# A change to a kernel

A Trainium2 kernel in raw Bass. Each change is traced through the code before it is run; then its result is given, and at the end why.

## The inputs

From the reference program:

~~~python
kernel_name = 'mk_prb_d1_jaxref_r8_fab4a4'
_drawn_inputs = setup_inputs
def setup_inputs(seed: int=0):
    np.random.seed(seed)
    _w = jnp.asarray
    def _L0_attn_setup():
        import jax, jax.numpy as jnp
        import numpy as np
        EPS = 1e-08
        GROUPS = 128
        def log_g(x):
            return jnp.where(x >= 0, jnp.log(jax.nn.relu(x) + 0.5 + EPS), -jax.nn.softplus(-x) + EPS)
        def grouped_linear(x, W):
            B, S, D = x.shape
            G = W.shape[0]
            xg = x.reshape(B, S, G, D // G)
            y = jnp.einsum('bsgi,goi->bsgo', xg, W)
            return y.reshape(B, S, -1)
        def parallel_scan_log(log_coeffs, log_values):
            a_star = jnp.cumsum(log_coeffs + EPS, axis=1)
            log_h0_plus_b_star = jax.lax.cumlogsumexp(log_values - a_star, axis=1)
            return jnp.exp(a_star + log_h0_plus_b_star)
        key = jax.random.key(seed)
        k_x, k_f, k_i, k_h = jax.random.split(key, 4)
        B, S, D, H = (4, 1024, 128, 128)
        din_g, dout_g = (D // GROUPS, H // GROUPS)
        fan_in = din_g
        bound = 1.0 / np.sqrt(fan_in)
        x_t = jax.random.normal(k_x, (B, S, D), dtype=jnp.float32)
        Wf = jax.random.uniform(k_f, (GROUPS, dout_g, din_g), jnp.float32, -bound, bound)
        Wi = jax.random.uniform(k_i, (GROUPS, dout_g, din_g), jnp.float32, -bound, bound)
        Wh = jax.random.uniform(k_h, (GROUPS, dout_g, din_g), jnp.float32, -bound, bound)
        return {'x_t': x_t, 'Wf': Wf, 'Wi': Wi, 'Wh': Wh}
    _L0_attn_in = _L0_attn_setup()
    def _L0_ffn_setup():
        import jax, jax.numpy as jnp
        import numpy as np
        TOP_K = 2
        key = jax.random.key(seed)
        ks = jax.random.split(key, 5)
        B, T, D, F, E = (4, 256, 128, 512, 8)
        s = 0.02
        return {'x': jax.random.normal(ks[0], (B, T, D), jnp.float32), 'gate_w': jax.random.normal(ks[1], (D, E), jnp.float32) * s, 'w1': jax.random.normal(ks[2], (E, D, F), jnp.float32) * s, 'w3': jax.random.normal(ks[3], (E, D, F), jnp.float32) * s, 'w2': jax.random.normal(ks[4], (E, F, D), jnp.float32) * s}
    _L0_ffn_in = _L0_ffn_setup()
    _d = {'L0_attn_x_t': _L0_attn_in['x_t'], 'L0_attn_Wf': _L0_attn_in['Wf'], 'L0_attn_Wi': _L0_attn_in['Wi'], 'L0_attn_Wh': _L0_attn_in['Wh'], 'L0_ffn_gate_w': _L0_ffn_in['gate_w'], 'L0_ffn_w1': _L0_ffn_in['w1'], 'L0_ffn_w3': _L0_ffn_in['w3'], 'L0_ffn_w2': _L0_ffn_in['w2']}
    _x0 = _d['L0_attn_x_t']
    _d['L0_attn_x_t'] = jax.random.normal(jax.random.fold_in(jax.random.key(seed), 1), (8, 256, 128), dtype=_x0.dtype)
    del _x0
    return _d
def setup_inputs(seed=0):
    import zlib
    import numpy as np
    out = dict(_drawn_inputs(seed))
    spreads = {}
    factors = {'L0_ffn_gate_w': 8.0,
     'L0_ffn_w1': 8.0,
     'L0_ffn_w3': 8.0,
     'L0_ffn_w2': 8.0,
     'L0_attn_Wf': 6.197,
     'L0_attn_Wi': 5.353}
    for name, (base, spread) in spreads.items():
        noise = np.random.default_rng([zlib.crc32(name.encode()), seed]).standard_normal(out[name].shape)
        drawn = base * np.exp(spread * noise) if base else spread * noise
        out[name] = jnp.asarray(drawn.astype(out[name].dtype))
    for name, factor in factors.items():
        out[name] = (out[name] * factor).astype(out[name].dtype)
    return out
~~~

## The kernel

This version passes the check below. Parts that the changes do not touch are left out, as marked.

~~~python
from contextlib import ExitStack
import concourse.bass as bass
from concourse import mybir
ALU = mybir.AluOpType
ACT = mybir.ActivationFunctionType
AX = mybir.AxisListType
F32 = mybir.dt.float32
F16 = mybir.dt.float16
BF16 = mybir.dt.bfloat16
I32 = mybir.dt.int32
F32R = mybir.dt.float32r
P = 128
TOP_K = 2
LN_EPS = 1e-5
EPS = 1e-8
# ... lines 16 to 21 stand in the diff
    B, S, D = x.shape
    E, _, F = w1.shape
    T = B * S
    NT = T // P
    FC = F // P
# ... lines 27 to 36 stand in the diff
            return ctx.enter_context(nc.sbuf_tensor(name, shape, dt))
# ... lines 38 to 47 stand in the diff
        ident = sb("ident", [P, P])
        before = sb("before", [P, P], BF16)
        ones = sb("ones", [P, P], BF16)
        expert_worth = sb("expert_worth", [P, E])
        block_edge = sb("block_edge", [P, NT])
        block_no = sb("block_no", [P, NB])
        slot_no = sb("slot_no", [P, P], F16)
        token_no1 = sb("token_no1", [P, NT])
# ... lines 56 to 62 stand in the diff
        root = sb("root", [P, NT])
        newton = sb("newton", [P, NT])
        rstd = sb("rstd", [P, NT])
        logits = sb("logits", [P, TOP_K, NT, E])
        hits = sb("hits", [P, NT, E])
        worth = sb("worth", [P, NT, E])
        best_worth = sb("best_worth", [P, NT])
        is_choice = sb("is_choice", [P, TOP_K, NT, E])
# ... lines 71 to 77 stand in the diff
        count = sb("count", [P, E])
        over_edge = sb("over_edge", [P, E, NT])
# ... lines 80 to 85 left out
        slot = sb("slot", [P, NSET])
        slot_i = sb("slot_i", [P, NSET], I32)
# ... lines 88 to 96 stand in the diff
        index = sb("index", [P, NB, 2], I32)
        passed = sb("passed", [1, NB, E])
# ... lines 99 to 123 stand in the diff
        consts_zero = sem("consts_zero")
        consts_ready = sem("consts_ready")
        minus_ready = sem("minus_ready")
        stats_ready = sem("stats_ready")
        moments_ready = sem("moments_ready")
        var_ready = sem("var_ready")
# ... lines 130 to 135 stand in the diff
        logits_ready = sem("logits_ready")
        routing_step = sem("routing_step")
        chosen_ready = sem("chosen_ready")
        counts_ready = sem("counts_ready")
        slot_ready = sem("slot_ready")
# ... lines 141 to 146 stand in the diff
        index_ready = sem("index_ready")
        expert_ready = sem("expert_ready")
        hi_ready = sem("hi_ready")
        lo_ready = sem("lo_ready")
        capped = sem("capped")
        exp_ready = sem("exp_ready")
        ln_ready = sem("ln_ready")
        hid_ready = sem("hid_ready")
        softplus_ready = sem("softplus_ready")
        diff_ready = sem("diff_ready")
        update_ready = sem("update_ready")
# ... lines 158 to 161 left out
        gathered = [sem(f"gathered{j}") for j in range(LOOP)]
        xgT_ps_ready = sem("xgT_ps_ready")
        xg_hi_ready = sem("xg_hi_ready")
        xg_lo_ready = sem("xg_lo_ready")
        gate_done = sem("gate_done")
        up_done = sem("up_done")
        silu_ready = sem("silu_ready")
        hb_ready = sem("hb_ready")
# ... lines 170 to 172 left out
        y_ps_ready = sem("y_ps_ready")
        yb_ready = sem("yb_ready")
        scattered = [sem(f"scattered{j}") for j in range(LOOP)]
        y_back = [sem(f"y_back{q}") for q in range(4)]
        first_added = sem("first_added")
        out_ready = sem("out_ready")
        out_stored = sem("out_stored")
# ... lines 180 to 185 stand in the diff
            return c if g is None else g * LOOP + c
        def need(eng, what, g, c):
            if g is not None:
                eng.wait_ge(what, g * LOOP + (c + 1))
            elif c >= 0:
                eng.wait_ge(what, c + 1)
        def landed(eng, what, g, c):
            turns = c // LOOP + 1
            if g is not None:
                eng.wait_ge(what[c % LOOP], g * 16 + 16 * turns)
            elif c >= 0:
                eng.wait_ge(what[c % LOOP], 16 * turns)
        def run_blocks(eng, body, lead):
            for b in range(lead):
                body(None, b)
            with eng.Fori(0, B) as g:
                for c in range(lead, lead + LOOP):
                    body(g, c)
            for b in range(lead + B * LOOP, NB):
                body(None, b)
        @block.sync
        def _(sp):
            for q in range(4):
                sp.dma_start(xs[:, q * QT:(q + 1) * QT, :], x_rows[:, q * QT:(q + 1) * QT, :]).then_inc(x_in[q], 16)
            sp.dma_start(gate_sb[:, :], gate_w).then_inc(cols_in, 16)
            for n, src in enumerate((Wf, Wi, Wh)):
# ... lines 212 to 218 stand in the diff
                else:
# ... lines 220 to 225 stand in the diff
            for q in range(4):
                for k in range(TOP_K):
                    rows = slice(k * T + q * QT * P, k * T + (q + 1) * QT * P)
                    sp.dma_start(y_back_at[k][:, q * QT:(q + 1) * QT, :],
                                 y_rows[rows, :].rearrange("(t p) d -> p t d", p=P)).then_inc(y_back[q], 16)
            for q in range(4):
                sp.wait_ge(out_ready, q + 1)
                sp.dma_start(out_rows[:, q * QT:(q + 1) * QT, :], base[:, q * QT:(q + 1) * QT, :]
                             ).then_inc(out_stored, 16)
            sp.wait_ge(out_stored, 64)
        @block.gpsimd
        def _(pool):
            nc.gpsimd.memset(ident[:, :], 0.0).then_inc(consts_zero, 1)
            nc.gpsimd.memset(before[:, :], 1.0).then_inc(consts_zero, 1)
            nc.gpsimd.memset(keep_going[:, :, :], 1.0).then_inc(consts_zero, 1)
            nc.gpsimd.memset(ones[:, :], 1.0).then_inc(consts_ready, 1)
            pool.wait_ge(consts_zero, 3)
            nc.gpsimd.affine_select(out=ident[:, :], in_=ident[:, :], compare_op=ALU.not_equal, fill=1.0,
                                    base=0, pattern=[[-1, P]], channel_multiplier=1).then_inc(consts_ready, 1)
            nc.gpsimd.affine_select(out=before[:, :], in_=before[:, :], compare_op=ALU.is_gt, fill=0.0,
                                    base=0, pattern=[[1, P]], channel_multiplier=-1).then_inc(consts_ready, 1)
            nc.gpsimd.memset(keep_going[:, :, 0:1], 0.0).then_inc(consts_ready, 1)
            for tile, pattern, start, per_partition in (
                    (expert_worth[:, :], [[-1, E]], E, 0), (block_edge[:, :], [[P, NT]], 0, 0),
                    (block_no[:, :], [[1, NB]], 0, 0), (slot_no[:, :], [[1, P]], 0, 0),
                    (token_no1[:, :], [[P, NT]], 1, 1), (dump_row[:, :], [[P, NB]], TOP_K * T + 1, 1)):
                nc.gpsimd.iota(tile, pattern, base=start, channel_multiplier=per_partition,
# ... lines 253 to 272 stand in the diff
                need(pool, xgT_ps_ready, None, b - LOOP)
                nc.gpsimd.indirect_dma_start(
                    xg[:, j, :], None, xn_rows, bass.IndirectOffsetOnAxis(ap=index[:, b, 0:1], axis=0)
                ).then_inc(gathered[j], 16)
            def scatter(b):
                need(pool, yb_ready, None, b)
                nc.gpsimd.indirect_dma_start(
                    y_rows, bass.IndirectOffsetOnAxis(ap=index[:, b, 1:2], axis=0), yb[:, b % LOOP, :], None
                ).then_inc(scattered[b % LOOP], 16)
            pool.wait_ge(index_ready, 1)
            pool.wait_ge(xn_stored, 16)
            for b in range(LOOP):
                gather(b)
            pool.wait_ge(index_ready, 2)
            for b in range(NB):
                if b + LOOP < NB:
                    gather(b + LOOP)
                if b >= 2:
                    scatter(b - 2)
            scatter(NB - 2)
            scatter(NB - 1)
        @block.scalar
        def _(act):
# ... lines 296 to 333 stand in the diff
                nc.scalar.activation(xg_hi[:, c % 2, :], xgT_ps, ACT.Copy).then_inc(xg_hi_ready, 1)
            def gate(g, c):
                need(act, gate_done, g, c)
                need(act, hb_ready, g, c - 2)
                nc.scalar.activation(silu[:, c % 2, :], gate_ps[c % 2][:, :], ACT.Silu).then_inc(silu_ready, 1)
            def hT_high(g, c):
# ... lines 340 to 363 stand in the diff
                for t in range(h * HT, (h + 1) * HT):
                    if t % QT == 0:
                        dve.wait_ge(x_in[t // QT], 16)
                    nc.vector.bn_stats(stats[:, t, :], xs[:, t, :]).then_inc(stats_ready, 1)
            def moments_of(h):
                for t in range(h * HT, (h + 1) * HT):
                    dve.wait_ge(stats_ready, t + 1)
                    nc.vector.bn_aggr(moments[:, t, :], stats[:, t, :]).then_inc(moments_ready, 1)
                dve.wait_ge(moments_ready, (h + 1) * HT)
                nc.vector.tensor_scalar(var[:, h * HT:(h + 1) * HT], moments[:, h * HT:(h + 1) * HT, 1], LN_EPS,
                                        None, ALU.add).then_inc(var_ready, 1)
            def normalised(h):
                at = slice(h * HT, (h + 1) * HT)
                dve.wait_ge(root_ready, h + 1)
                nc.vector.reciprocal(rstd[:, at], root[:, at]).then_inc(rstd_step, 1)
                dve.wait_ge(rstd_step, 4 * h + 1)
                nc.vector.tensor_tensor(newton[:, at], rstd[:, at], rstd[:, at], ALU.mult).then_inc(rstd_step, 1)
                dve.wait_ge(rstd_step, 4 * h + 2)
                nc.vector.scalar_tensor_tensor(out=newton[:, at], in0=var[:, at], scalar=-0.5, in1=newton[:, at],
                                               op0=ALU.mult, op1=ALU.mult).then_inc(rstd_step, 1)
                dve.wait_ge(rstd_step, 4 * h + 3)
# ... lines 385 to 392 stand in the diff
            moments_of(0)
            stats_of(1)
# ... lines 395 to 400 stand in the diff
            dve.wait_ge(logits_ready, 4)
            nc.vector.tensor_copy(flat(logits[:, 0, :, :]), logits_ps).then_inc(routing_step, 1)
            dve.wait_ge(routing_step, 1)
            for k in range(TOP_K):
                nc.vector.tensor_reduce(top_logit[:, k, :], logits[:, k, :, :], AX.X, ALU.max
                                        ).then_inc(routing_step, 1)
                dve.wait_ge(routing_step, 6 * k + 2)
                nc.vector.tensor_tensor(hits[:, :, :], logits[:, k, :, :], bcast(top_logit[:, k, :], [[1, NT], [0, E]]),
                                        ALU.is_equal).then_inc(routing_step, 1)
                dve.wait_ge(routing_step, 6 * k + 3)
                nc.vector.tensor_tensor(worth[:, :, :], hits[:, :, :], bcast(expert_worth[:, :], [[0, NT], [1, E]]),
                                        ALU.mult).then_inc(routing_step, 1)
                dve.wait_ge(routing_step, 6 * k + 4)
                nc.vector.tensor_reduce(best_worth[:, :], worth[:, :, :], AX.X, ALU.max).then_inc(routing_step, 1)
                dve.wait_ge(routing_step, 6 * k + 5)
                nc.vector.tensor_tensor(is_choice[:, k, :, :], worth[:, :, :],
                                        bcast(best_worth[:, :], [[1, NT], [0, E]]), ALU.is_equal
                                        ).then_inc(routing_step, 1)
                dve.wait_ge(routing_step, 6 * k + 6)
                if k == 0:
                    nc.vector.scalar_tensor_tensor(out=flat(logits[:, 1, :, :]), in0=flat(is_choice[:, 0, :, :]),
                                                   scalar=MASKED, in1=flat(logits[:, 0, :, :]), op0=ALU.mult,
                                                   op1=ALU.add).then_inc(routing_step, 1)
                    dve.wait_ge(routing_step, 7)
# ... lines 425 to 430 stand in the diff
            dve.wait_ge(routing_step, 13)
            nc.vector.tensor_tensor(over_edge[:, :, :], bcast(count[:, :], [[1, E], [0, NT]]),
                                    bcast(block_edge[:, :], [[0, E], [1, NT]]), ALU.is_gt).then_inc(routing_step, 1)
            dve.wait_ge(routing_step, 15)
            nc.vector.tensor_reduce(blocks[:, :], over_edge[:, :, :], AX.X, ALU.add).then_inc(routing_step, 1)
            dve.wait_ge(routing_step, 16)
            nc.vector.tensor_tensor_scan(blocks_end[:, :], ones[:, 0:E], blocks[:, :], 0.0, ALU.mult, ALU.add).then_inc(routing_step, 1)
            dve.wait_ge(routing_step, 17)
            nc.vector.tensor_tensor(first_block[:, :], blocks_end[:, :], blocks[:, :], ALU.subtract).then_inc(routing_step, 1)
            dve.wait_ge(routing_step, 18)
            nc.vector.tensor_scalar(run_add[:, :, 0], first_block[:, :], float(P), None, ALU.mult).then_inc(routing_step, 1)
# ... lines 442 to 447 left out
            nc.vector.tensor_tensor(slot_of[:, :, :], earlier_ps.rearrange("p (t e) -> p t e", e=E),
                                    tile_base[:, :, :].rearrange("p e t -> p t e"), ALU.add).then_inc(routing_step, 1)
            dve.wait_ge(routing_step, 21)
            nc.vector.tensor_tensor(picked[:, :, :, :].rearrange("p k t e -> p k (t e)"),
                                    is_choice[:, :, :, :].rearrange("p k t e -> p k (t e)"),
                                    bcast(slot_of[:, :, :], [[0, TOP_K], [1, NT * E]]), ALU.mult).then_inc(routing_step, 1)
            dve.wait_ge(routing_step, 22)
            nc.vector.tensor_reduce(slot[:, :].rearrange("p (k t) -> p k t", k=TOP_K), picked[:, :, :, :],
                                    AX.X, ALU.add).then_inc(routing_step, 1)
# ... lines 457 to 459 left out
            nc.vector.tensor_scalar(slot_row_i[:, :], slot_i[:, :], P - 1, None, ALU.bitwise_and).then_inc(slot_ready, 1)
# ... lines 461 to 473 stand in the diff
                                        ).then_inc(in_row_ready, 1)
            nc.vector.tensor_tensor(passed[:, :, :], bcast(block_no[0:1, :], [[1, NB], [0, E]]),
                                    bcast(first_block[0:1, :], [[0, NB], [1, E]]), ALU.is_ge).then_inc(routing_step, 1)
            dve.wait_ge(routing_step, 26)
# ... lines 478 to 487 stand in the diff
            nc.vector.scalar_tensor_tensor(out=empty[:, :], in0=any1[:, :], scalar=0.0, in1=dump_row[:, :],
                                           op0=ALU.is_equal, op1=ALU.mult).then_inc(routing_step, 1)
            nc.vector.scalar_tensor_tensor(out=dest_a[:, :], in0=any1[:, :], scalar=-1.0, in1=second[:, :],
# ... lines 491 to 509 stand in the diff
                nc.vector.tensor_tensor(xg_lo[:, c % 2, :], xgT_ps, xg_hi[:, c % 2, :].bitcast(F32), ALU.subtract
                                        ).then_inc(xg_lo_ready, 1)
            def gated(g, c):
# ... lines 513 to 541 stand in the diff
                tiles = bass.ds(r * (S // P), S // P)
                nc.vector.tensor_tensor(base[:, tiles, :], h_ps.rearrange("p (t d) -> p t d", d=D), xs[:, tiles, :],
# ... lines 544 to 549 stand in the diff
                if g is not None and c % LOOP == 2:
                    scanned(g)
                if g is not None and c % LOOP == 0:
                    added(g)
# ... lines 554 to 590 stand in the diff
            logits_of(3)
            pe.wait_ge(chosen_ready, 1)
            picks = chosen[:, :, :].rearrange("p t e -> p (t e)")
            nc.tensor.matmul(earlier_ps, before[:, :], picks, start=True, stop=True)
            nc.tensor.matmul(total_ps, ones[:, :], picks, start=True, stop=True).then_inc(counts_ready, 1)
            pe.wait_ge(in_block_ready, 1)
            for k in range(TOP_K):
                for t in range(NT):
                    pe.wait_ge(in_row_ready, k * NT + t + 1)
# ... lines 600 to 625 stand in the diff
                for f in range(FC):
# ... lines 627 to 641 stand in the diff
                for t in range(S // P):
# ... lines 643 to 665 stand in the diff
    import numpy as _np
# ... lines 667 to 682 left out
~~~

## The check

Each version is built for the chip and then run in the instruction-level simulator with its race detector on. The run must end, and the outputs must be finite and agree with the reference within bounds. A version can fail by a data race, a semaphore race, a deadlock, NaN or inf, wrong values, a read of memory that it has not written, or a refusal by the build. The simulator fills memory that was never written with NaN and refuses most reads of bytes that still belong to an earlier tile.

## Change 1, to the kernel above

~~~diff
--- before.py
+++ after.py
@@ -16,6 +16,8 @@
 LOOP = 4
 GATE_CAP = 40.0
 MASKED = -3.0e38
+WARM_START = 110
+WARM_BLOCKS = 30
 def bcast(ap, pattern, offset=0):
     return bass.AP(ap.tensor, ap.offset + offset, [list(ap.ap[0])] + pattern)
 def mixed_layer(nc, x, Wf, Wi, Wh, gate_w, w1, w3, w2, out):
@@ -27,10 +29,10 @@
     NSET = TOP_K * NT
     NB = T * TOP_K // P + E - 1
     assert D == P and T <= 2 ** 11 and 2 * LOOP < NB and S == 2 * P
-    HALF = NT // 2
+    ROW = D + TOP_K
     x_rows = x.rearrange("b (h p) d -> p (b h) d", p=P)
     out_rows = out.rearrange("b (h p) d -> p (b h) d", p=P)
-    xn_rows = nc.dram_tensor("xn_rows", [T, D], F32).ap()
+    xn_rows = nc.dram_tensor("xn_rows", [T, ROW], F32).ap()
     y_rows = nc.dram_tensor("y_rows", [(TOP_K * NT + NB) * P, D], F32).ap()
     with ExitStack() as ctx:
         def sb(name, shape, dt=F32):
@@ -38,10 +40,9 @@
         def sem(name):
             return ctx.enter_context(nc.semaphore(name))
         W1, W3, W2 = 0, 1, 2
-        HALVES = 2
-        raw = sb("raw", [P, 3, E * F])
-        hi = sb("hi", [P, 3 * E * F], F32R)
-        lo = sb("lo", [P, 3 * E * F], F32R)
+        HI, LO = 0, 1
+        split = sb("split", [P, 2, 3 * E * F], F32R)
+        raw = split[:, LO, :].bitcast(F32)
         gate_sb = sb("gate_sb", [P, E])
         gru_cols = sb("gru_cols", [P, 3])
         minus_cols = sb("minus_cols", [P, 3])
@@ -56,7 +57,7 @@
         dump_row = sb("dump_row", [P, NB])
         keep_going = sb("keep_going", [P, E, NT])
         xs = sb("xs", [P, NT, D])
-        xn = sb("xn", [P, NT, D])
+        xn = sb("xn", [P, NT, ROW])
         stats = sb("stats", [P, NT, 6])
         moments = sb("moments", [P, NT, 2])
         var = sb("var", [P, NT])
@@ -71,7 +72,6 @@
         chosen = sb("chosen", [P, NT, E], BF16)
         top_logit = sb("top_logit", [P, TOP_K, NT])
         picked = sb("picked", [P, TOP_K, NT, E])
-        share = sb("share", [P, TOP_K, NT])
         gap = sb("gap", [P, NT])
         gap_exp = sb("gap_exp", [P, NT])
         gap_sum = sb("gap_sum", [P, NT])
@@ -88,9 +88,11 @@
         slot_block = sb("slot_block", [P, NSET], I32)
         slot_row_i = sb("slot_row_i", [P, NSET], I32)
         slot_row = sb("slot_row", [P, NSET])
+        in_row = sb("in_row", [P, NSET, P], F16)
         in_block = sb("in_block", [P, NSET, NB], F16)
         inv1 = sb("inv1", [P, TOP_K, NB])
         second = sb("second", [P, NB])
+        is_first = sb("is_first", [P, NB])
         any1 = sb("any1", [P, NB])
         empty = sb("empty", [P, NB])
         dest_a = sb("dest_a", [P, NB])
@@ -99,25 +101,27 @@
         expert_f = sb("expert_f", [1, NB])
         expert_at = sb("expert_at", [1, NB], I32)
         xnT = sb("xnT", [P, T])
-        f_part = xn[:, :, :].rearrange("p t d -> p (t d)")
-        base = xn
+        f_part = sb("f_part", [P, T])
+        base = xn[:, :, 0:D]
         i_part = sb("i_part", [P, T])
-        hid = raw[:, W1, 0:T]
-        relu_seq, keep_seq, value_seq, h_seq = (raw[:, W3, n * S:(n + 1) * S] for n in range(4))
-        xg = sb("xg", [P, LOOP, D])
+        hid = sb("hid", [P, T])
+        relu_seq, keep_seq, value_seq, h_seq = (sb(f"{what}_seq", [P, S]) for what in ("relu", "keep", "value", "h"))
+        xg = sb("xg", [P, LOOP, ROW])
         xg_hi = sb("xg_hi", [P, 2, P], F32R)
         xg_lo = sb("xg_lo", [P, 2, P], F32R)
-        silu, hb = (raw[:, W1, T + n * 2 * F:T + (n + 1) * 2 * F].rearrange("p (j f) -> p j f", j=2) for n in range(2))
+        silu = sb("silu", [P, 2, F])
+        hb = sb("hb", [P, 2, F])
         hT_hi = sb("hT_hi", [P, 2, F], F32R)
         hT_lo = sb("hT_lo", [P, 2, F], F32R)
+        slot_share = sb("slot_share", [P, 2])
         yb = sb("yb", [P, LOOP, D])
-        in_row = raw[:, W1, T:2 * T].bitcast(F16).rearrange("p (s r) -> p s r", r=P)
-        y_back_at = [raw[:, W2, k * T:(k + 1) * T].rearrange("p (t d) -> p t d", d=D) for k in range(TOP_K)]
+        y_back_at = [raw[:, k * T:(k + 1) * T].rearrange("p (t d) -> p t d", d=D) for k in range(TOP_K)]
         bank = [ctx.enter_context(nc.psum_tensor(f"bank{n}", [P, 512], F32)) for n in range(8)]
         gate_ps, up_ps, hT_ps = bank[0:2], bank[2:4], bank[4]
-        xgT_ps, y_ps, h_ps = bank[5][:, 0:P], bank[6][:, 0:P], bank[7][:, 0:S]
+        xgT_ps, y_ps, h_ps = bank[5][:, 0:P], bank[6][:, 0:2 * P], bank[7][:, 0:S]
         logits_ps, earlier_ps, total_ps = (bank[n][:, 0:NT * E] for n in (4, 5, 6))
         inverse_ps = bank[7][:, 0:TOP_K * NB]
+        idle_ps = bank[7][:, 2 * P:3 * P]
         x_in = [sem(f"x_in{q}") for q in range(4)]
         cols_in = sem("cols_in")
         raw_in = [sem(f"raw_in{n}") for n in range(6)]
@@ -130,6 +134,7 @@
         root_ready = sem("root_ready")
         rstd_step = sem("rstd_step")
         xn_ready = sem("xn_ready")
+        xn_rest_ready = sem("xn_rest_ready")
         xn_stored = sem("xn_stored")
         xnT_ps_ready = sem("xnT_ps_ready")
         xnT_ready = sem("xnT_ready")
@@ -141,6 +146,7 @@
         gap_ready = sem("gap_ready")
         gap_exp_ready = sem("gap_exp_ready")
         share_step = sem("share_step")
+        slot_share_ready = sem("slot_share_ready")
         in_row_ready = sem("in_row_ready")
         in_block_ready = sem("in_block_ready")
         inverse_ready = sem("inverse_ready")
@@ -180,6 +186,7 @@
         block = ctx.enter_context(nc.Block())
         QT = NT // 4
         HT = NT // 2
+        OWN = HT - 3
         RAW = 4 * F
         NCONST = 10
         def number(g, c):
@@ -212,7 +219,7 @@
                 sp.dma_start(gru_cols[:, n:n + 1], src.rearrange("g o i -> g (o i)")).then_inc(cols_in, 16)
             for n in range(6):
                 experts = slice(n % 2 * 4, n % 2 * 4 + 4)
-                dst = raw[:, n // 2, n % 2 * RAW:(n % 2 + 1) * RAW]
+                dst = raw[:, n * RAW:(n + 1) * RAW]
                 if n // 2 == W2:
                     sp.dma_start(dst.rearrange("p (e c d) -> p e c d", e=4, c=FC),
                                  w2[experts].rearrange("e (c p) d -> p e c d", p=P)).then_inc(raw_in[n], 16)
@@ -220,6 +227,8 @@
                     sp.dma_start(dst.rearrange("p (e f) -> p e f", e=4),
                                  (w1, w3)[n // 2][experts].rearrange("e p f -> p e f")).then_inc(raw_in[n], 16)
             sp.wait_ge(xn_ready, 2)
+            sp.wait_ge(xn_rest_ready, 2)
+            sp.wait_ge(share_step, 3)
             sp.dma_start(xn_rows.rearrange("(t p) d -> p t d", p=P), xn[:, :, :]).then_inc(xn_stored, 16)
             for b in range(NB - LOOP, NB):
                 landed(sp, scattered, None, b)
@@ -253,20 +262,18 @@
                                allow_small_or_imprecise_dtypes=True).then_inc(consts_ready, 1)
             pool.wait_ge(cols_in, 64)
             nc.gpsimd.tensor_scalar(minus_cols[:, :], gru_cols[:, :], -1.0, None, ALU.mult).then_inc(minus_ready, 1)
-            pool.wait_ge(xnT_ready, 4)
-            pool.wait_ge(minus_ready, 1)
-            pool.wait_ge(xn_stored, 16)
-            for n, part in enumerate((f_part, i_part[:, :])):
-                nc.gpsimd.tensor_scalar(part, xnT[:, :], minus_cols[:, n:n + 1], GATE_CAP, ALU.mult,
-                                        ALU.min).then_inc(capped, 1)
+            for h in range(2):
+                pool.wait_ge(rstd_step, 4 * h + 4)
+                for t in range(h * HT + OWN, (h + 1) * HT):
+                    last = nc.gpsimd.tensor_scalar(xn[:, t, 0:D], xs[:, t, :], moments[:, t, 0:1], rstd[:, t:t + 1],
+                                                   ALU.subtract, ALU.mult)
+                last.then_inc(xn_rest_ready, 1)
             def low_part(n):
                 pool.wait_ge(hi_ready, n + 1)
                 at = slice(n * RAW, (n + 1) * RAW)
-                nc.gpsimd.tensor_tensor(lo[:, at], raw[:, n // 2, n % 2 * RAW:(n % 2 + 1) * RAW],
-                                        hi[:, at].bitcast(F32), ALU.subtract).then_inc(lo_ready, 1)
-            low_part(0)
-            low_part(1)
-            for n in range(2, 6):
+                nc.gpsimd.tensor_tensor(split[:, LO, at], raw[:, n * RAW:(n + 1) * RAW],
+                                        split[:, HI, at].bitcast(F32), ALU.subtract).then_inc(lo_ready, 1)
+            for n in range(6):
                 low_part(n)
             def gather(b):
                 j = b % LOOP
@@ -296,38 +303,40 @@
             nc.scalar.preload_act_table(ACT.Sqrt)
             def high_part(n):
                 act.wait_ge(raw_in[n], 16)
-                nc.scalar.activation(hi[:, n * RAW:(n + 1) * RAW], raw[:, n // 2, n % 2 * RAW:(n % 2 + 1) * RAW],
+                nc.scalar.activation(split[:, HI, n * RAW:(n + 1) * RAW], raw[:, n * RAW:(n + 1) * RAW],
                                      ACT.Copy).then_inc(hi_ready, 1)
             def turned(q):
                 act.wait_ge(xnT_ps_ready, q + 1)
                 nc.scalar.activation(xnT[:, q * QT * P:(q + 1) * QT * P], bank[q][:, :], ACT.Copy
                                      ).then_inc(xnT_ready, 1)
-            for h in range(2):
+            def std_of(h):
                 act.wait_ge(var_ready, h + 1)
                 nc.scalar.activation(root[:, h * HT:(h + 1) * HT], var[:, h * HT:(h + 1) * HT], ACT.Sqrt
                                      ).then_inc(root_ready, 1)
+            std_of(0)
+            std_of(1)
             nc.scalar.preload_act_table_set("natural_log_exp_and_others")
-            for q in range(4):
-                turned(q)
+            turned(0)
+            turned(1)
             high_part(0)
-            high_part(1)
-            act.wait_ge(capped, 1)
-            nc.scalar.activation(f_part, f_part, ACT.Exp).then_inc(exp_ready, 1)
-            act.wait_ge(capped, 2)
-            nc.scalar.activation(i_part[:, :], i_part[:, :], ACT.Exp).then_inc(exp_ready, 1)
-            act.wait_ge(exp_ready, 1)
-            nc.scalar.activation(f_part, f_part, ACT.Ln, bias=1.0).then_inc(ln_ready, 1)
-            act.wait_ge(exp_ready, 2)
-            nc.scalar.activation(i_part[:, :], i_part[:, :], ACT.Ln, bias=1.0).then_inc(ln_ready, 1)
+            turned(2)
+            turned(3)
+            for n in range(1, 4):
+                high_part(n)
             act.wait_ge(gap_ready, 1)
             nc.scalar.activation(gap_exp[:, :], gap[:, :], ACT.Exp).then_inc(gap_exp_ready, 1)
-            for n in range(2, 6):
-                high_part(n)
+            high_part(4)
+            high_part(5)
+            act.wait_ge(capped, 8)
+            for part in (f_part[:, :], i_part[:, :]):
+                nc.scalar.activation(part, part, ACT.Exp).then_inc(exp_ready, 1)
+            for n, part in enumerate((f_part[:, :], i_part[:, :])):
+                act.wait_ge(exp_ready, n + 1)
+                nc.scalar.activation(part, part, ACT.Ln, bias=1.0).then_inc(ln_ready, 1)
             act.wait_ge(xnT_ready, 4)
-            act.wait_ge(lo_ready, 1)
-            nc.scalar.activation(hid, xnT[:, :], ACT.Sigmoid, scale=gru_cols[:, 2:3]).then_inc(hid_ready, 1)
+            nc.scalar.activation(hid[:, :], xnT[:, :], ACT.Sigmoid, scale=gru_cols[:, 2:3]).then_inc(hid_ready, 1)
             act.wait_ge(diff_ready, 1)
-            nc.scalar.activation(i_part[:, :], f_part, ACT.Sigmoid).then_inc(update_ready, 1)
+            nc.scalar.activation(i_part[:, :], f_part[:, :], ACT.Sigmoid).then_inc(update_ready, 1)
             def xg_high(g, c):
                 need(act, xgT_ps_ready, g, c)
                 need(act, up_done, g, c - 2)
@@ -340,24 +349,16 @@
                 need(act, hT_ps_ready, g, c)
                 need(act, y_ps_ready, g, c - 2)
                 nc.scalar.activation(hT_hi[:, c % 2, :], hT_ps[:, :], ACT.Copy).then_inc(hT_hi_ready, 1)
-            def result(g, c):
-                need(act, y_ps_ready, g, c)
-                landed(act, scattered, g, c - LOOP)
-                nc.scalar.activation(yb[:, c % LOOP, :], y_ps, ACT.Copy).then_inc(yb_ready, 1)
             def act_block(g, c):
                 if g is not None or c < NB - 1:
                     xg_high(g, c + 1)
                 gate(g, c)
                 if g is not None or c > 0:
                     hT_high(g, c - 1)
-                if g is not None or c > 1:
-                    result(g, c - 2)
             nc.scalar.preload_act_table(ACT.Silu)
             xg_high(None, 0)
-            run_blocks(act, act_block, LOOP + 2)
+            run_blocks(act, act_block, LOOP + 1)
             hT_high(None, NB - 1)
-            result(None, NB - 2)
-            result(None, NB - 1)
         @block.vector
         def _(dve):
             def stats_of(h):
@@ -385,8 +386,8 @@
                 nc.vector.scalar_tensor_tensor(out=rstd[:, at], in0=newton[:, at], scalar=1.5, in1=rstd[:, at],
                                                op0=ALU.add, op1=ALU.mult).then_inc(rstd_step, 1)
                 dve.wait_ge(rstd_step, 4 * h + 4)
-                for t in range(h * HT, (h + 1) * HT):
-                    last = nc.vector.tensor_scalar(xn[:, t, :], xs[:, t, :], moments[:, t, 0:1], rstd[:, t:t + 1],
+                for t in range(h * HT, h * HT + OWN):
+                    last = nc.vector.tensor_scalar(xn[:, t, 0:D], xs[:, t, :], moments[:, t, 0:1], rstd[:, t:t + 1],
                                                    ALU.subtract, ALU.mult)
                 last.then_inc(xn_ready, 1)
             stats_of(0)
@@ -395,6 +396,15 @@
             normalised(0)
             moments_of(1)
             normalised(1)
+            def capped_gates(q):
+                dve.wait_ge(xnT_ready, q + 1)
+                at = slice(q * QT * P, (q + 1) * QT * P)
+                for n, part in enumerate((f_part, i_part)):
+                    nc.vector.tensor_scalar(part[:, at], xnT[:, at], minus_cols[:, n:n + 1], GATE_CAP, ALU.mult,
+                                            ALU.min).then_inc(capped, 1)
+            dve.wait_ge(minus_ready, 1)
+            for q in range(3):
+                capped_gates(q)
             def flat(tile):
                 return tile.rearrange("p t e -> p (t e)")
             dve.wait_ge(consts_ready, NCONST)
@@ -425,6 +435,7 @@
             nc.vector.tensor_tensor(chosen[:, :, :], is_choice[:, 0, :, :], is_choice[:, 1, :, :], ALU.add
                                     ).then_inc(chosen_ready, 1)
             nc.vector.tensor_tensor(gap[:, :], top_logit[:, 1, :], top_logit[:, 0, :], ALU.subtract).then_inc(gap_ready, 1)
+            capped_gates(3)
             dve.wait_ge(counts_ready, 1)
             nc.vector.tensor_reduce(count[:, :], total_ps.rearrange("p (t e) -> p e t", e=E), AX.X, ALU.add).then_inc(routing_step, 1)
             nc.vector.tensor_copy(run_add[:, :, 1:NT], total_ps.rearrange("p (t e) -> p e t", e=E)[:, :, 0:NT - 1]).then_inc(routing_step, 1)
@@ -461,13 +472,18 @@
             nc.vector.tensor_scalar(slot_block[:, :], slot_i[:, :], 7, None, ALU.logical_shift_right).then_inc(slot_ready, 1)
             dve.wait_ge(slot_ready, 2)
             nc.vector.tensor_copy(slot_row[:, :], slot_row_i[:, :]).then_inc(slot_ready, 1)
+            dve.wait_ge(gap_exp_ready, 1)
+            nc.vector.tensor_scalar(gap_sum[:, :], gap_exp[:, :], 1.0, None, ALU.add).then_inc(share_step, 1)
+            dve.wait_ge(share_step, 1)
+            nc.vector.reciprocal(xn[:, :, D], gap_sum[:, :]).then_inc(share_step, 1)
+            dve.wait_ge(share_step, 2)
+            nc.vector.tensor_tensor(xn[:, :, D + 1], xn[:, :, D], gap_exp[:, :], ALU.mult).then_inc(share_step, 1)
             nc.vector.tensor_tensor(in_block[:, :, :], bcast(slot_block[:, :], [[1, NSET], [0, NB]]),
                                     bcast(block_no[:, :], [[0, NSET], [1, NB]]), ALU.is_equal).then_inc(routing_step, 1)
             dve.wait_ge(routing_step, 25)
             nc.vector.tensor_tensor(in_block[:, :, :].rearrange("p (k t) b -> p k t b", k=TOP_K),
                                     in_block[:, :, :].rearrange("p (k t) b -> p k t b", k=TOP_K),
                                     bcast(token_no1[:, :], [[0, TOP_K], [1, NT], [0, NB]]), ALU.mult).then_inc(in_block_ready, 1)
-            dve.wait_ge(lo_ready, 2)
             dve.wait_ge(slot_ready, 3)
             for n in range(NSET):
                 nc.vector.tensor_scalar(in_row[:, n, :], slot_no[:, :], slot_row[:, n:n + 1], None, ALU.is_equal
@@ -478,10 +494,16 @@
             nc.vector.tensor_reduce(expert_f[:, :], passed[:, :, :], AX.X, ALU.add).then_inc(routing_step, 1)
             dve.wait_ge(routing_step, 27)
             nc.vector.tensor_scalar(expert_at[:, :], expert_f[:, :], float(F), -float(F), ALU.mult, ALU.add).then_inc(expert_ready, 1)
+            def softplus(n, part):
+                dve.wait_ge(ln_ready, n + 1)
+                nc.vector.scalar_tensor_tensor(out=part, in0=xnT[:, :], scalar=minus_cols[:, n:n + 1],
+                                               in1=part, op0=ALU.mult, op1=ALU.max).then_inc(softplus_ready, 1)
+            softplus(0, f_part[:, :])
             dve.wait_ge(inverse_ready, 1)
             nc.vector.tensor_copy(inv1[:, :, :].rearrange("p k b -> p (k b)"), inverse_ps).then_inc(routing_step, 1)
             dve.wait_ge(routing_step, 28)
             nc.vector.tensor_tensor(any1[:, :], inv1[:, 0, :], inv1[:, 1, :], ALU.add).then_inc(routing_step, 1)
+            nc.vector.tensor_scalar(is_first[:, :], inv1[:, 1, :], 0.0, None, ALU.is_equal)
             nc.vector.tensor_scalar(second[:, :], inv1[:, 1, :], 0.0, float(T), ALU.is_gt, ALU.mult).then_inc(routing_step, 1)
             dve.wait_ge(routing_step, 30)
             nc.vector.tensor_scalar(index[:, :, 0], any1[:, :], -1.0, 0.0, ALU.add, ALU.max).then_inc(index_ready, 1)
@@ -491,19 +513,16 @@
                                            op0=ALU.add, op1=ALU.add).then_inc(routing_step, 1)
             dve.wait_ge(routing_step, 32)
             nc.vector.tensor_tensor(index[:, :, 1], dest_a[:, :], empty[:, :], ALU.add).then_inc(index_ready, 1)
-            dve.wait_ge(minus_ready, 1)
-            for n, part in enumerate((f_part, i_part[:, :])):
-                dve.wait_ge(ln_ready, n + 1)
-                nc.vector.scalar_tensor_tensor(out=part, in0=xnT[:, :], scalar=minus_cols[:, n:n + 1],
-                                               in1=part, op0=ALU.mult, op1=ALU.max).then_inc(softplus_ready, 1)
+            softplus(1, i_part[:, :])
             dve.wait_ge(softplus_ready, 2)
-            nc.vector.tensor_tensor(f_part, f_part, i_part[:, :], ALU.subtract).then_inc(diff_ready, 1)
-            dve.wait_ge(gap_exp_ready, 1)
-            nc.vector.tensor_scalar(gap_sum[:, :], gap_exp[:, :], 1.0, None, ALU.add).then_inc(share_step, 1)
-            dve.wait_ge(share_step, 1)
-            nc.vector.reciprocal(share[:, 0, :], gap_sum[:, :]).then_inc(share_step, 1)
-            dve.wait_ge(share_step, 2)
-            nc.vector.tensor_tensor(share[:, 1, :], share[:, 0, :], gap_exp[:, :], ALU.mult).then_inc(share_step, 1)
+            nc.vector.tensor_tensor(f_part[:, :], f_part[:, :], i_part[:, :], ALU.subtract).then_inc(diff_ready, 1)
+            def share_of(g, c):
+                landed(dve, gathered, g, c)
+                need(dve, hb_ready, g, c - 2)
+                nc.vector.scalar_tensor_tensor(out=slot_share[:, c % 2:c % 2 + 1], in0=xg[:, c % LOOP, D:D + 1],
+                                               scalar=is_first[:, bass.ds(number(g, c), 1)],
+                                               in1=xg[:, c % LOOP, D + 1:D + 2], op0=ALU.mult, op1=ALU.max
+                                               ).then_inc(slot_share_ready, 1)
             def xg_low(g, c):
                 need(dve, xg_hi_ready, g, c)
                 need(dve, up_done, g, c - 2)
@@ -513,29 +532,36 @@
                 need(dve, up_done, g, c)
                 need(dve, silu_ready, g, c)
                 need(dve, hT_ps_ready, g, c - 2)
-                nc.vector.tensor_tensor(hb[:, c % 2, :], silu[:, c % 2, :], up_ps[c % 2][:, :], ALU.mult
-                                        ).then_inc(hb_ready, 1)
+                need(dve, slot_share_ready, g, c)
+                nc.vector.scalar_tensor_tensor(out=hb[:, c % 2, :], in0=silu[:, c % 2, :],
+                                               scalar=slot_share[:, c % 2:c % 2 + 1], in1=up_ps[c % 2][:, :],
+                                               op0=ALU.mult, op1=ALU.mult).then_inc(hb_ready, 1)
             def hT_low(g, c):
                 need(dve, hT_hi_ready, g, c)
                 need(dve, y_ps_ready, g, c - 2)
                 nc.vector.tensor_tensor(hT_lo[:, c % 2, :], hT_ps[:, :], hT_hi[:, c % 2, :].bitcast(F32), ALU.subtract
                                         ).then_inc(hT_lo_ready, 1)
+            def result(g, c):
+                need(dve, y_ps_ready, g, c)
+                landed(dve, scattered, g, c - LOOP)
+                nc.vector.tensor_tensor(yb[:, c % LOOP, :], y_ps[:, 0:P], y_ps[:, P:2 * P], ALU.add
+                                        ).then_inc(yb_ready, 1)
             def gated_update(r):
                 seq = bass.ds(r * S, S)
-                nc.vector.tensor_scalar(relu_seq, xnT[:, seq], gru_cols[:, 2:3], 0.0, ALU.mult, ALU.max
+                nc.vector.tensor_scalar(relu_seq[:, :], xnT[:, seq], gru_cols[:, 2:3], 0.0, ALU.mult, ALU.max
                                         ).then_inc(seq_step, 1)
-                nc.vector.tensor_scalar(keep_seq, i_part[:, seq], -1.0 - EPS, 1.0 + EPS, ALU.mult, ALU.add
+                nc.vector.tensor_scalar(keep_seq[:, :], i_part[:, seq], -1.0 - EPS, 1.0 + EPS, ALU.mult, ALU.add
                                         ).then_inc(seq_step, 1)
                 dve.wait_ge(seq_step, r * 4 + 2)
-                nc.vector.scalar_tensor_tensor(out=value_seq, in0=hid[:, seq], scalar=0.5 + EPS, in1=relu_seq,
+                nc.vector.scalar_tensor_tensor(out=value_seq[:, :], in0=hid[:, seq], scalar=0.5 + EPS, in1=relu_seq[:, :],
                                                op0=ALU.min, op1=ALU.add).then_inc(seq_step, 1)
             def scanned(r):
                 seq = bass.ds(r * S, S)
                 dve.wait_ge(seq_step, r * 4 + 3)
-                nc.vector.tensor_tensor(value_seq, value_seq, i_part[:, seq], ALU.mult
+                nc.vector.tensor_tensor(value_seq[:, :], value_seq[:, :], i_part[:, seq], ALU.mult
                                         ).then_inc(seq_step, 1)
                 dve.wait_ge(seq_step, r * 4 + 4)
-                nc.vector.tensor_tensor_scan(h_seq, keep_seq, value_seq, 0.0, ALU.mult, ALU.add
+                nc.vector.tensor_tensor_scan(h_seq[:, :], keep_seq[:, :], value_seq[:, :], 0.0, ALU.mult, ALU.add
                                              ).then_inc(h_seq_ready, 1)
             def added(r):
                 dve.wait_ge(h_ps_ready, r + 1)
@@ -544,6 +570,7 @@
                                         ALU.add).then_inc(base_ready, 1)
             def dve_block(g, c):
                 if g is not None or c < NB - 1:
+                    share_of(g, c + 1)
                     xg_low(g, c + 1)
                 if g is not None and c % LOOP == 1:
                     gated_update(g)
@@ -554,37 +581,44 @@
                 gated(g, c)
                 if g is not None or c > 0:
                     hT_low(g, c - 1)
+                if g is not None or c > 1:
+                    result(g, c - 2)
             dve.wait_ge(hid_ready, 1)
             dve.wait_ge(update_ready, 1)
+            share_of(None, 0)
             xg_low(None, 0)
-            run_blocks(dve, dve_block, LOOP + 1)
+            run_blocks(dve, dve_block, LOOP + 2)
             hT_low(None, NB - 1)
-            dve.wait_ge(share_step, 3)
+            result(None, NB - 2)
+            result(None, NB - 1)
             dve.wait_ge(base_ready, B)
             for q in range(4):
+                tiles = slice(q * QT, (q + 1) * QT)
                 dve.wait_ge(y_back[q], 32)
-                for k in range(TOP_K):
-                    if k == 1:
-                        dve.wait_ge(first_added, q + 1)
-                    for t in range(q * QT, (q + 1) * QT):
-                        last = nc.vector.scalar_tensor_tensor(out=base[:, t, :], in0=y_back_at[k][:, t, :],
-                                                              scalar=share[:, k, t:t + 1], in1=base[:, t, :],
-                                                              op0=ALU.mult, op1=ALU.add)
-                    last.then_inc(first_added if k == 0 else out_ready, 1)
+                nc.vector.tensor_tensor(base[:, tiles, :], base[:, tiles, :], y_back_at[0][:, tiles, :], ALU.add
+                                        ).then_inc(first_added, 1)
+                dve.wait_ge(first_added, q + 1)
+                nc.vector.tensor_tensor(base[:, tiles, :], base[:, tiles, :], y_back_at[1][:, tiles, :], ALU.add
+                                        ).then_inc(out_ready, 1)
         @block.tensor
         def _(pe):
             pe.wait_ge(consts_ready, NCONST)
             pe.wait_ge(cols_in, 64)
+            def stay_warm(count):
+                for _ in range(count):
+                    nc.tensor.matmul(idle_ps, ones[:, :], before[:, :], start=True, stop=True)
             def logits_of(q):
                 pe.wait_ge(xnT_ready, q + 1)
                 for t in range(q * QT, (q + 1) * QT):
                     last = nc.tensor.matmul(logits_ps[:, t * E:(t + 1) * E], xnT[:, t * P:(t + 1) * P], gate_sb[:, :],
                                             start=True, stop=True)
                 last.then_inc(logits_ready, 1)
+            stay_warm(WARM_START)
             for q in range(4):
                 pe.wait_ge(xn_ready, q // 2 + 1)
+                pe.wait_ge(xn_rest_ready, q // 2 + 1)
                 for t in range(q * QT, (q + 1) * QT):
-                    last = nc.tensor.transpose(bank[q][:, (t % QT) * P:(t % QT + 1) * P], xn[:, t, :], ident[:, :])
+                    last = nc.tensor.transpose(bank[q][:, (t % QT) * P:(t % QT + 1) * P], xn[:, t, 0:D], ident[:, :])
                 last.then_inc(xnT_ps_ready, 1)
                 if q > 0:
                     logits_of(q - 1)
@@ -600,26 +634,26 @@
                     last = nc.tensor.matmul(inverse_ps[:, k * NB:(k + 1) * NB], in_row[:, k * NT + t, :],
                                             in_block[:, k * NT + t, :], start=(t == 0), stop=(t == NT - 1))
             last.then_inc(inverse_ready, 1)
+            stay_warm(WARM_BLOCKS)
             def weights_of(g, c):
                 return pe.value_load(expert_at[0:1, bass.ds(number(g, c), 1)], min_val=0, max_val=(E - 1) * F)
-            def product(out_ps, x_hi, x_lo, at, width, start, stop):
-                nc.tensor.matmul(out_ps, x_hi, hi[:, bass.ds(at, width)], start=start, stop=False)
-                nc.tensor.matmul(out_ps, x_hi, lo[:, bass.ds(at, width)], start=False, stop=False)
-                return nc.tensor.matmul(out_ps, x_lo, hi[:, bass.ds(at, width)], start=False, stop=stop)
+            def weights(part, at, width):
+                return split[:, part, bass.ds(at, width)]
+            def product(out_ps, j, at):
+                nc.tensor.matmul(out_ps, xg_hi[:, j, :], weights(HI, at, F), start=True, stop=False)
+                nc.tensor.matmul(out_ps, xg_hi[:, j, :], weights(LO, at, F), start=False, stop=False)
+                return nc.tensor.matmul(out_ps, xg_lo[:, j, :], weights(HI, at, F), start=False, stop=True)
             def turn_x(g, c):
                 landed(pe, gathered, g, c)
                 need(pe, xg_lo_ready, g, c - 1)
-                nc.tensor.transpose(xgT_ps, xg[:, c % LOOP, :], ident[:, :]).then_inc(xgT_ps_ready, 1)
-            def up(g, c):
+                nc.tensor.transpose(xgT_ps, xg[:, c % LOOP, 0:D], ident[:, :]).then_inc(xgT_ps_ready, 1)
+            def up(g, c, at):
                 j = c % 2
-                at = weights_of(g, c)
                 need(pe, xg_lo_ready, g, c)
                 need(pe, silu_ready, g, c - 2)
                 need(pe, hb_ready, g, c - 2)
-                product(gate_ps[j][:, :], xg_hi[:, j, :], xg_lo[:, j, :], at + W1 * E * F, F, True, True
-                        ).then_inc(gate_done, 1)
-                product(up_ps[j][:, :], xg_hi[:, j, :], xg_lo[:, j, :], at + W3 * E * F, F, True, True
-                        ).then_inc(up_done, 1)
+                product(gate_ps[j][:, :], j, at + W1 * E * F).then_inc(gate_done, 1)
+                product(up_ps[j][:, :], j, at + W3 * E * F).then_inc(up_done, 1)
             def turn_h(g, c):
                 need(pe, hb_ready, g, c)
                 need(pe, hT_lo_ready, g, c - 1)
@@ -627,15 +661,17 @@
                     last = nc.tensor.transpose(hT_ps[:, f * P:(f + 1) * P], hb[:, c % 2, f * P:(f + 1) * P],
                                                ident[:, :])
                 last.then_inc(hT_ps_ready, 1)
-            def down(g, c):
+            def down(g, c, at):
                 j = c % 2
-                at = weights_of(g, c)
                 need(pe, hT_lo_ready, g, c)
                 need(pe, yb_ready, g, c - 1)
                 for f in range(FC):
                     rows = slice(f * P, (f + 1) * P)
-                    last = product(y_ps, hT_hi[:, j, rows], hT_lo[:, j, rows], at + (W2 * E * F + f * D), D,
-                                   f == 0, f == FC - 1)
+                    w_at = at + (W2 * E * F + f * D)
+                    nc.tensor.matmul(y_ps.rearrange("p (n d) -> p n d", n=2), hT_hi[:, j, rows],
+                                     split[:, :, bass.ds(w_at, D)], start=(f == 0), stop=False)
+                    last = nc.tensor.matmul(y_ps[:, P:2 * P], hT_lo[:, j, rows], weights(HI, w_at, D),
+                                            start=False, stop=(f == FC - 1))
                 last.then_inc(y_ps_ready, 1)
             def turn_seq(r):
                 pe.wait_ge(h_seq_ready, r + 1)
@@ -643,23 +679,28 @@
                     last = nc.tensor.transpose(h_ps[:, t * P:(t + 1) * P], h_seq[:, t * P:(t + 1) * P], ident[:, :])
                 last.then_inc(h_ps_ready, 1)
             def pe_block(g, c):
+                if g is not None or c > 1:
+                    turn_h(g, c - 2)
+                if g is not None or c > 2:
+                    down_at = weights_of(g, c - 3)
+                up_at = weights_of(g, c)
+                if g is not None or c > 2:
+                    down(g, c - 3, down_at)
                 if g is not None or c < NB - 1:
                     turn_x(g, c + 1)
-                up(g, c)
+                up(g, c, up_at)
                 if g is not None and c % LOOP == 3:
                     turn_seq(g)
-                if g is not None or c > 0:
-                    turn_h(g, c - 1)
-                if g is not None or c > 1:
-                    down(g, c - 2)
             pe.wait_ge(expert_ready, 1)
             pe.wait_ge(index_ready, 1)
             pe.wait_ge(lo_ready, 6)
             turn_x(None, 0)
             run_blocks(pe, pe_block, LOOP)
+            turn_h(None, NB - 2)
+            down(None, NB - 3, weights_of(None, NB - 3))
             turn_h(None, NB - 1)
-            down(None, NB - 2)
-            down(None, NB - 1)
+            down(None, NB - 2, weights_of(None, NB - 2))
+            down(None, NB - 1, weights_of(None, NB - 1))
 _INS = ['L0_attn_x_t', 'L0_attn_Wf', 'L0_attn_Wi', 'L0_attn_Wh', 'L0_ffn_gate_w', 'L0_ffn_w1', 'L0_ffn_w3', 'L0_ffn_w2']
 _OUTS = [((8, 256, 128), 'float32')]
 def kernel(**inputs):
~~~

### Trace

1. Hunks in order.
 - Constants: `WARM_START`, `WARM_BLOCKS` added; `ROW = D + TOP_K` = 130; `xn_rows` becomes [2048, 130].
 - `raw`, `hi`, `lo` become `split` [P, 2, 12288], with `raw` a view of its LO half. `share` goes. `in_row`, `hid`, the `*_seq` tiles, `silu`, `hb` and `f_part` get their own tiles. `is_first`, `slot_share` are new. `y_ps` is 256 wide; `idle_ps` = bank 7, columns 256 to 383.
 - SP: load targets, and more waits before the `xn_rows` store.
 - Pool: normalises the last 3 tiles of each half; `low_part` works in place.
 - ACT: reordered; `result` removed; lead `LOOP + 2` to `LOOP + 1`.
 - DVE: `capped_gates`, early shares, `is_first`, `share_of`, scaled `hb`, `result`; lead `LOOP + 1` to `LOOP + 2`; shorter tail.
 - PE: warm-up matmuls, double-width `down`, reordered `pe_block`.

2. Does `split` hold the old layout? RAW = 2048 and 6 × 2048 = 12288. W2 starts at 8192 = `W2 * E * F`. `low_part(n)` reads `raw` and writes the same bytes after `hi_ready` n+1, so `high_part(n)` has finished reading. SBUF shrinks: 144 KiB becomes 96 KiB, against about 36 KiB of new tiles. `y_back_at` covers LO columns 0 to 4095; SP writes it only after the last four scatters, the last of which follows every `up`. Closed.

3. Are all 130 columns of `xn` written before the store? DVE writes tiles 0-4 and 8-12, Pool 5-7 and 13-15, and DVE writes columns D and D+1. SP waits `xn_ready` 2, `xn_rest_ready` 2 and `share_step` 3. Pool reads `rstd` after `rstd_step` 4h+4. Closed.

4. Startup cycle? ACT `std_of(1)` needs `var_ready` 2. DVE reaches it after `normalised(0)`, which needs only `root_ready` 1. PE transposes need Pool's tiles, which need only `rstd_step`. DVE issues `gap` before `capped_gates(3)`; ACT waits `gap_ready` and later `capped` 8 = 4 quarters × 2. `softplus(0)` needs `ln_ready` 1, which needs nothing later from DVE. Closed.

5. Does `is_first`, with no increment, reach its reader? `second` follows it on DVE and raises `routing_step` to 30, which DVE awaits. The Trainium skill's VectorE page says one intervening DVE op removes the stale read; here there are several, plus that wait. `(first × is_first) max second` gives the first share for a first choice, since it is at least the second share, and the second share otherwise. Closed.

6. Is bank 7 free during `stay_warm(WARM_BLOCKS)`? The last inverse matmul does `.then_inc(inverse_ready, 1)`, then PE issues 30 matmuls to `idle_ps` in bank 7. DVE waits only `inverse_ready` 1 and copies `inverse_ps` from bank 7. Nothing orders the pair. The Trainium skill's PSUM page calls a TensorE write and a VectorE read of one bank and quadrant a collision, even at disjoint columns. Whether they meet depends on when `softplus(0)` lets DVE through. A possible conflict.

7. Is `xg` protected for its new reader? `gather(4)` rewrites slot 0 after `xgT_ps_ready` 1. PE's `turn_x(None, 0)` waits for no `share_of(0)`, and no scatter wait has yet held Pool. So DVE's read of `xg[:, 0, 128:130]` is unordered with that DMA write. `gather(5)` and `gather(6)` are alike. At b = 3 Pool has passed `scatter(0)`, whose `yb_ready` 1 comes from `result(0)` in DVE block 2, after `share_of(3)`; later gathers are closed. A second possible race.

8. Is `down` sound? Moving operand [P, 2, 128] gives 256 columns, HI × hi in the first half and LO × hi in the second. `start=(f == 0)` clears the bank's bits, the same matmul writes both halves, and the later matmuls add. `result` then reads `y_ps[:, 0:P]` and `y_ps[:, P:2 * P]`, two PSUM tensor inputs. The Trainium skill's PSUM page says the second reads as zeros with no error; the lost part is the correction terms. A hazard whose treatment by build and simulator is unsettled.

9. Does the PE order close against DVE and ACT? PE block c does `turn_h(c-2)`, `down(c-3)`, `turn_x(c+1)`, `up(c)`. DVE block c then needs `xg_hi` c+1, `up_done` c and `hT_ps` c-2, all available. `hT_low(c-1)` needs `turn_h(c-1)`, first in PE block c+1, which needs hb c-1 and hT_lo c-2, both already issued. `result(c-2)` needs `down(c-2)` in PE block c+1, whose hT_lo c-2 and yb c-3 come from DVE block c-1. The basic pipeline closes.

10. Trip counts: NB = 32 + 7 = 39, B = 8. ACT lead 5 loops blocks 5 to 36, then 37 and 38. PE lead 4 loops 4 to 35, then 36 to 38. DVE lead 6 loops 6 to 37, then 38. The tails finish `down` and `result` for 36 to 38. Totals close.

11. Does the DVE lead of 6 suit the recurrent stages inside `dve_block`? Their conditions are unchanged: `c % LOOP == 1` calls `gated_update(g)`, `== 2` calls `scanned(g)`, `== 0` calls `added(g)`.
 - Before, c ran 5, 6, 7, 8: update at 5, scan at 6, add at 8. Each step preceded its consumer.
 - Now `for c in range(lead, lead + LOOP)` gives 6, 7, 8, 9. At c = 6, 6 % 4 = 2, so `scanned(g)` comes first. `gated_update(g)` comes at c = 9.

12. With g = 0 at c = 6: blocks 0 to 5 ran with `g` None, so no `gated_update` was issued and `seq_step` is 0. `scanned(0)` executes `dve.wait_ge(seq_step, r * 4 + 3)`, which needs 3. The only printed increments of `seq_step` are three in `gated_update` and one inside `scanned` after this wait, all later on the same DVE queue. No other printed engine raises it.

13. Can the others move DVE on? No. PE soon stops at `turn_seq(0)`, which waits for `h_seq_ready` 1, ACT then lacks its next transpose result, and Pool and SP wait on `yb_ready` and `scattered`. The last trip, g = 7, would have the same inversion.

14. Weighing: the DVE queue waits on its own later instructions on every schedule, so the stall in the first loop trip is certain. The bank 7 overlap and the `xg` overwrite lie earlier in the program, but as printed they are only possible overlaps; a strict ordering detector could name one of them first. The two-PSUM-input add is a further risk. The forecast is a hang at `scanned(0)`.

Verdict before the run: it deadlocks (chance of passing: 3 in 100).

### Result

The version was refused by the build.

~~~text
AssertionError: tensor_tensor: in0 and in1 cannot both be in PSUM; an instruction reads at most one non-scalar input from PSUM (copy one to SBUF first)
  line 590, in _: run_blocks(dve, dve_block, LOOP + 2)
  line 207, in run_blocks: body(None, b)
  line 585, in dve_block: result(g, c - 2)
  line 547, in result: nc.vector.tensor_tensor(yb[:, c % LOOP, :], y_ps[:, 0:P], y_ps[:, P:2 * P], ALU.add
~~~

## Trying a fix

Step 8 found it: line 547's two `y_ps` halves are the refused `in0` and `in1`. One strided `tensor_reduce` adds them through one PSUM input. The refusal preceded any run, so steps 6, 7 and 11-12 remain open; their bank, gather wait and stage residues are mended too.

~~~diff
--- before.py
+++ after.py
@@ -122,5 +122,5 @@
         logits_ps, earlier_ps, total_ps = (bank[n][:, 0:NT * E] for n in (4, 5, 6))
         inverse_ps = bank[7][:, 0:TOP_K * NB]
-        idle_ps = bank[7][:, 2 * P:3 * P]
+        idle_ps = bank[0][:, 0:P]
         x_in = [sem(f"x_in{q}") for q in range(4)]
         cols_in = sem("cols_in")
@@ -279,4 +279,5 @@
                 j = b % LOOP
                 need(pool, xgT_ps_ready, None, b - LOOP)
+                need(pool, slot_share_ready, None, b - LOOP)
                 nc.gpsimd.indirect_dma_start(
                     xg[:, j, :], None, xn_rows, bass.IndirectOffsetOnAxis(ap=index[:, b, 0:1], axis=0)
@@ -545,5 +546,5 @@
                 need(dve, y_ps_ready, g, c)
                 landed(dve, scattered, g, c - LOOP)
-                nc.vector.tensor_tensor(yb[:, c % LOOP, :], y_ps[:, 0:P], y_ps[:, P:2 * P], ALU.add
+                nc.vector.tensor_reduce(yb[:, c % LOOP, :], y_ps.rearrange("p (n d) -> p d n", n=2), AX.X, ALU.add
                                         ).then_inc(yb_ready, 1)
             def gated_update(r):
@@ -573,9 +574,9 @@
                     share_of(g, c + 1)
                     xg_low(g, c + 1)
+                if g is not None and c % LOOP == 2:
+                    gated_update(g)
+                if g is not None and c % LOOP == 3:
+                    scanned(g)
                 if g is not None and c % LOOP == 1:
-                    gated_update(g)
-                if g is not None and c % LOOP == 2:
-                    scanned(g)
-                if g is not None and c % LOOP == 0:
                     added(g)
                 gated(g, c)
~~~

The reduction names `y_ps` once and keeps one `yb_ready` increment per block. Update, scan and add now fall at c = 6, 7 and 9, and `turn_seq(0)` at PE block 7 follows `turn_x` of block 8, so no cycle appears. Bank 0 is free during both warm-ups. Each reused gather slot waits for its `share_of`. The main remaining risk is a build or simulator objection to the double-width `down`, which has not yet run. Chance of passing: 77 in 100.

The patched version passed the check.

The run confirms that the build accepts the strided sum and that the whole patched version passes the check; it was not run on a chip. The patch cures the refused operand. The stage shift, the gather wait and the bank move were not tested alone. The wait is redundant from `gather(7)` on: Pool has by then passed `scatter(b - 7)` before `gather(b)`, and the `yb_ready` that this scatter waits for comes after `share_of(b - 4)` on DVE. The scan now falls in the block of its `turn_seq`.

## Why change 1 failed

The deciding rule is on the Trainium skill's PSUM page: a VectorE instruction takes at most one tensor input from PSUM, and pointer scalars do not count. Before the change `result` ran on ACT as `nc.scalar.activation(yb[:, c % LOOP, :], y_ps, ACT.Copy)`, with a single PSUM input, because `product` had already accumulated all three terms into one `y_ps`.

On a chip. The build refuses this version, so no program exists and nothing reaches a chip.

The trace in hindsight. Step 8 reached the right line and the right rule, then left it as "A hazard whose treatment by build and simulator is unsettled". An operand that the engine cannot take is a property of the single instruction, readable from `y_ps` and the call. It should have been weighed as a likely build refusal, which comes before any execution.

Step 14 instead ranked a hang first, although a refused program cannot hang. Steps 11 to 13 count correctly, but no run reached that hang. The patched version removes it by shifting the residues.

Steps 6 and 7 were not run either. The patched version moves `idle_ps` to bank 0, and `gather` also waits for `slot_share_ready`, so the first overlap is closed there by the use of another bank and the second by order; no run shows which of them the detector would have named.

To carry over. When a change gives a VectorE instruction a PSUM operand, as when it splits an accumulator into two halves that must be joined, count the tensor inputs in PSUM: at most one is allowed, and a pointer scalar does not count. Rank such an operand fault ahead of any hang or race, since the build meets it first.
